# A change to a kernel

A Trainium2 kernel in raw Bass. Each change is traced through the code before it is run; then its result is given, and at the end why.

## The inputs

From the reference program:

~~~python
kernel_name = 'mk_decoder_postln_d1_seqx_r8_d3d1ed'
~~~

The reference program's inputs, by name, type and shape:

~~~text
x: float32 [64, 64, 256]
ctx_2048: float32 [64, 64, 256]
L0_attn_qkv_w: float32 [768, 256]
L0_attn_qkv_b: float32 [768]
L0_attn_out_w: float32 [256, 256]
L0_attn_out_b: float32 [256]
L0_attn_alibi_slopes: float32 [16]
L0_xattn_Wh: float32 [2, 128, 128]
L0_xattn_wg_w: float32 [256, 256]
L0_xattn_wo_w: float32 [256, 256]
L0_xattn_gn_gamma: float32 [256]
L0_xattn_gn_beta: float32 [256]
L0_ffn_gate_w: float32 [64, 256]
L0_ffn_experts_w1: float32 [64, 176, 256]
L0_ffn_experts_w2: float32 [64, 256, 176]
L0_ffn_shared_gate_up: float32 [704, 256]
L0_ffn_shared_down: float32 [256, 352]
~~~

## The kernel

This version passes the check below. Parts that the changes do not touch are left out, as marked.

~~~python
from contextlib import ExitStack
import math
import numpy as np
import concourse.bass as bass
from concourse import mybir
F32 = mybir.dt.float32
BF16 = mybir.dt.bfloat16
I32 = mybir.dt.int32
U32 = mybir.dt.uint32
ACT = mybir.ActivationFunctionType
ALU = mybir.AluOpType
AX = mybir.AxisListType.X
P = 128
B, S, D = 64, 64, 256
T = B * S
NT = T // P
H, HD = 16, 16
VD = HD + 1
RH = 2
E, I, K = 64, 176, 6
# ... lines 21 to 23 left out
SE = (0, P, SH - P)
BLOCKS = T * K // P + E
# ... lines 26 to 33 stand in the diff
ORD = NT + 1
ORDER = [8 * m + 2 * g + par for g in range(4) for m in range(2) for par in range(2)]
LN_EPS, GN_EPS = 1e-5, 1e-3
PAGE = ("need", "start", "filled", "beyond", "taken", "base", "place", "moved", "top")
# ... lines 38 to 41 left out
UW = 2 * (IM + IQ) + 2 * D
QUAD_CREDIT = {"ux_evac": 4, "silu_done": 5, "y_evac": 6}
# ... lines 44 to 50 stand in the diff
        sems = {}
        def sem(name):
            if name not in sems:
                sems[name] = ctx.enter_context(nc.semaphore(name))
            return sems[name]
        def ev(name, t):
            n = PER_TILE.get(name, 1)
            return sem(name), (t + 1 + CREDIT) * n
# ... lines 59 to 67 left out
        def tiles(eng, lags, ways=2):
            deep = -(-max(l for l, _ in lags) // ways) * ways
            for s in range(deep):
                for l, f in lags:
                    if s - l >= 0:
                        f((s - l) // ways, (s - l) % ways)
            with eng.Fori(0, (NT - deep) // ways) as i:
                for r in range(ways):
                    for l, f in lags:
                        f(i + (deep + r - l) // ways, (r - l) % ways)
            for s in range(NT, NT + deep):
                for l, f in lags:
                    if 0 <= s - l < NT:
                        f((s - l) // ways, (s - l) % ways)
        def expert_of(group, v):
            return (group & (E - 1)) + ((group >> (4 + 2 * v)) & 3) if v else group & (E - 1)
        def quad(name, q):
            return sem(name), q + 1 + QUAD_CREDIT[name]
        def quads(eng, lags, looked_up=(), table=None, per=1, top=1 << 12):
            deep = 4
            looped = eng.value_load(looped_n[0:1, 0:1], min_val=T * K // P // 8 - deep // 2, max_val=BLOCKS // 8 - deep // 2)
            def words_of(q):
                return [eng.value_load(table[0:1, bass.ds(q * per + v, 1)], min_val=0, max_val=top - 1) for v in range(per)]
            def run(k_of, wanted, words=None, then=None):
                for s in range(2):
                    word = words[s] if words else None
                    for n, (l, f) in enumerate(lags):
                        if wanted(s - l):
                            k, u = k_of(s - l), (s - l) % 2
                            if f in looked_up:
                                if word is None:
                                    word = words_of(2 * k + u)
                                f(k, u, *word)
                            else:
                                f(k, u)
                        if n == 0 and then is not None:
                            then(s)
            for g in range(deep // 2):
                run(lambda x: (x + 2 * g) // 2, lambda x: x + 2 * g >= 0)
            if looked_up:
                first_q = deep - max(l for l, f in lags if f in looked_up)
                ahead = []
                for n in range(2 * per):
                    reg = eng.alloc_register()
                    ahead.append(reg)
                    eng.reg_load(reg, table[0:1, first_q * per + n:first_q * per + n + 1])
            with eng.Fori(0, looped) as i:
                if looked_up:
                    words = [[eng.snap(ahead[r * per + v], min_val=0, max_val=top - 1) for v in range(per)] for r in range(2)]
                    def load_ahead(s):
                        for n in range(s * per, (s + 1) * per):
                            eng.reg_load(ahead[n], table[0:1, bass.ds(i * (2 * per) + (first_q + 2) * per + n, 1)])
                    run(lambda x: i + (deep + x) // 2, lambda x: True, words, load_ahead)
                else:
# ... lines 122 to 127 stand in the diff
            return consts[name][0]
        first_consts = ("ident", "wht", "wqkv", "bqk", "bv", "kpar", "rel", "causal", "slopes", "wout", "bout",
                        "tri_f")
        kc = "(c p) n -> p c n"
        ident = const("ident", a["ident"], [P, P])
# ... lines 133 to 147 left out
        beta = const("beta", a["beta"], [P, 2])
        wgate = const("wgate", a["gate_t"].rearrange(kc, p=P), [P, 2, E])
        pair = const("pair", a["pair"], [P, P])
        tri_f = const("tri_f", a["tri"], [P, P])
# ... lines 152 to 158 stand in the diff
        ones = sb("ones", [P, P], BF16)
        bqs = sb("bqs", [P, 2])
        m2 = sb("m2", [P, RH, P])
        eps = sb("eps", [P, 2])
# ... lines 163 to 169 stand in the diff
        def part(shape):
            n = math.prod(shape)
# ... lines 172 to 175 left out
        xtall = part([NT, 2, P])
# ... lines 177 to 183 left out
        bias = part([H, S])
# ... lines 185 to 214 left out
        chosen = [sb(f"chosen{u}", [P, E], BF16) for u in range(2)]
        topm = [sb(f"topm{u}", [P, 8]) for u in range(2)]
# ... lines 217 to 224 stand in the diff
        pages = [sb(f"pages{u}", [P, E]) for u in range(2)]
        taken_pages = part([NT, E])
# ... lines 227 to 229 left out
        row = [sb(f"row{u}", [P, ROW]) for u in range(4)]
# ... lines 231 to 243 left out
        packed = sb("packed", [1, BW // 4], I32)
# ... lines 245 to 259 left out
        ur = carve(8, ROW)
        uxt = carve(16, P)
        x_used[0] = NT * 2 * P
        uw = carve(8, UW)
# ... lines 264 to 274 stand in the diff
        ps_q, ps_k = ([psum[:, 0, (2 * m + i) * P:(2 * m + i + 1) * P] for m in range(2)] for i in range(2))
# ... lines 276 to 290 left out
        ps_uy = psum[:, 4:8, 0:D]
        block = ctx.enter_context(nc.Block())
        def rows(t):
            return bass.ds(t * P, P)
        def slot(buf, t):
            names = "bcd"[:len(buf.shape) - 2]
            spaced = " ".join(names)
            return buf[:, bass.ds(t, 1)].rearrange(f"p a {spaced} -> p (a {names[0]}) {' '.join(names[1:])}")
        def load(eng, dst, src, name):
            eng.dma_start(dst, src).then_inc(sem(name), 16)
        def ld(name, k, u, n=1):
            return sem(f"{name}{u}"), 16 * n * (k + 1)
# ... lines 303 to 308 left out
                eng.dma_start(junk[0:1, n:n + 1], a["ident"][0:1, n:n + 1]).then_inc(sem(name), 16)
        def two(stage):
            return lambda k, u: stage(2 * k + u // 2, u % 2)
        primed = [0]
        n_first, n_late = 16 * len(first_consts), 16 * (len(consts) - len(first_consts) + 2)
        def settle(eng):
            eng.sem_inc(sem("waits_passed"), 1)
        @block.sync
        def _(sp):
            for name in first_consts:
                sp.dma_start(consts[name][0][:], consts[name][1]).then_inc(sem("first_consts"), 16)
# ... lines 320 to 322 left out
            sp.wait_ge(sem("zeroed"), 5)
            def load_a(k, u):
                t = 2 * k + u
                sp.wait_ge(*ev("xnb_done", t - 2))
                load(sp, xn[u][:], a["x"][rows(2 * k + u), :], f"xn_ld{u}")
            def fill(k, u):
                for i in range(2):
                    sp.dma_start(listd[bass.ds((2 * (2 * k + u) + i) * FILL * P, FILL * P), :]
                                 .rearrange("(h p) n -> p h n", p=P), zeros[:]).then_inc(sem("filled"), 16)
            tiles(sp, [(0, load_a), (0, fill)])
            def load_b(k, u):
                t = 4 * k + u
                sp.wait_ge(*ev("a_added", t - 4))
                load(sp, cbt[u][:], a["ctx_t"][:, bass.ds(t * P, P)].rearrange("(c p) n -> p c n", p=P), f"cbt_ld{u}")
            tiles(sp, [(0, load_b)], ways=4)
            def load_c(k, u):
# ... lines 339 to 345 stand in the diff
                  .then_inc(sem("w_ld"), 16)
            for i in range(WS):
                if i:
                    sp.wait_ge(sem("w_ld"), 16 * i)
                load_weights(i, i)
            sp.wait_ge(sem("tables"), 1)
            with sp.Fori(1, E // WS) as k:
                for i in range(WS):
                    e = WS * k + i
                    done = sp.value_load(first[0:1, bass.ds(e - WS + 1, 1)], min_val=0, max_val=BLOCKS)
                    sp.wait_ge(sem("w_ld"), 16 * e)
                    settle(sp)
                    sp.wait_ge(sem("w_copied"), done + 4 * CREDIT)
# ... lines 359 to 372 stand in the diff
            credit(pe, "qk_ready", "v_ready", "s_ready", "pt_ready", "o_ready", "ot_ready", "r_ready",
                   "xbt_ready", "mxt_ready", "a_added", "zw_ready", "co_ready", "ct_ready",
                   "cr_ready", "x2t_ready", "lg_ready", "gu_ready", "rank_ready", "sd_ready",
                   "ux_ready", "h_ready", "y_ready")
# ... lines 377 to 381 left out
            def project_v(k, u):
                t = 2 * k + u
                pe.wait_ge(*ld("xt_ld", k, u))
# ... lines 385 to 590 left out
                m.then_inc(sem("y_ready"), 1)
            def b_up(k, u):
                q = 2 * k + u
                pe.wait_ge(*quad("ux_evac", q))
                pe.wait_ge(*quad("silu_done", q - 1))
                pe.wait_ge(*ev("w_copied", q))
# ... lines 597 to 609 left out
            def b_x_t(k, u):
                q = 2 * k + u
                pe.wait_ge(sem(f"ur_ld{u}"), 64 * (k + 1))
                pe.wait_ge(*quad("ux_evac", q - 1))
                for v in range(4):
                    for c in range(2):
                        m = pe.transpose(ps_ux[:, v // 2, (2 * (v % 2) + c) * P:(2 * (v % 2) + c + 1) * P],
                                         ur[:, 4 * u + v, c * P:(c + 1) * P], ident[:])
                m.then_inc(sem("ux_ready"), 1)
            quads(pe, [(3, b_down), (2, b_up), (1, b_x_t)])
        @block.scalar
# ... lines 621 to 627 stand in the diff
            act.wait_ge(sem("bqs_done"), 1)
            act.wait_ge(sem("vbd_zeroed"), 6)
            act.wait_ge(sem("m2_ready"), 1)
            act.activation(m2[:], ps_ot, ACT.Copy).then_inc(sem("m2_done"), 1)
# ... lines 632 to 645 left out
            def norm_apply(name, t, u, src, dst=None):
                act.wait_ge(*ev(name + "_rstd", t))
                _, _, _, _, rs, y = ln[name, u]
                act.activation(y[:] if dst is None else dst, src, ACT.Identity, bias=shift[name, u][1][:],
                               scale=rs[:]).then_inc(sem(name + "_done"), 1)
# ... lines 651 to 690 left out
            def xbt_evac(k, u):
                t = 2 * k + u
                act.wait_ge(*ev("xbt_ready", t))
                act.activation(slot(xtall, t), ps_bt, ACT.Copy).then_inc(sem("xbt_evac"), 1)
            tiles(act, [(0, xbt_evac)])
            def z_evac(k, u):
# ... lines 697 to 699 left out
                act.activation(zt[u][:], ps_z, ACT.Copy).then_inc(sem("z_evac"), 1)
            def w_evac(k, u):
# ... lines 702 to 704 left out
                act.activation(wt[u][:], ps_w, ACT.Relu).then_inc(sem("w_evac"), 1)
            def group_apply(k, u):
# ... lines 707 to 709 left out
                act.activation(ln["gn", u][5][:], ps_co, ACT.Identity, bias=pair_sh[u][:, 0:1],
                               scale=pair_rs[u][:, 0:1]).then_inc(sem("gn_done"), 1)
            def apply2(k, u):
# ... lines 713 to 719 stand in the diff
                               scale=pair_rs[own][:, 1:2]).then_inc(sem("ln2_done"), 1)
            def scale_shift(k, u):
# ... lines 722 to 724 left out
                for c in range(2):
                    q = act.activation(yt[u][:, c, :], ps_ct[:, c, :], ACT.Identity, bias=beta[:, c:c + 1],
                                       scale=gamma[:, c:c + 1])
                q.then_inc(sem("yt_done"), 1)
            def x2t_evac(k, u):
# ... lines 730 to 732 left out
                act.activation(x2t[u][:], ps_x2t, ACT.Copy).then_inc(sem("x2t_evac"), 1)
            def lg_evac(k, u):
# ... lines 735 to 737 left out
                act.activation(lg[u][:, 0:E], ps_lg, ACT.Copy).then_inc(sem("lg_evac"), 1)
            def top6_negative(k, u):
                t = 2 * k + u
                act.wait_ge(*ev("top_done", t))
                act.wait_ge(*ev("wexp_done", t - 2))
                act.activation(ntop[u][:], top[u][:, 0:1], ACT.Copy, scale=-1.0).then_inc(sem("ntop_done"), 1)
# ... lines 744 to 751 stand in the diff
                act.activation(row[u][:, D:D + K], topi[u % 2][:, 0:K], ACT.Copy).then_inc(sem("tope_done"), 1)
            def th_g(k, u):
                t = 2 * k + u
                act.wait_ge(*ev("gu_ready", t))
# ... lines 756 to 762 stand in the diff
            act.wait_ge(*ev("scattered", NT - 1))
# ... lines 764 to 780 stand in the diff
                act.wait_ge(*half("h_ready", q, 0))
# ... lines 782 to 789 left out
            def store_e(k, u):
                t = 4 * k + u
                act.wait_ge(*ev("ln3_done", t))
                act.dma_start(out[rows(t), :], ln["ln3", u][5][:]).then_inc(sem(f"out_st{u}"), 16)
            tiles(act, [(0, apply3), (0, store_e)], ways=4)
            for u in range(4):
                act.wait_ge(sem(f"out_st{u}"), 16 * (NT // 4 + 1))
        @block.gpsimd
        def _(pool):
            pool.memset(eps[:, 0:1], LN_EPS).then_inc(sem("pool_const"), 1)
# ... lines 800 to 807 stand in the diff
            pool.wait_ge(sem("first_consts"), n_first)
            def rstd(name, col, ways=2):
                def stage(k, u):
                    t = ways * k + u
                    _, _, mv, ve, rs, _ = ln[name, u]
                    pool.wait_ge(*ev(name + "_mv", t))
                    pool.tensor_tensor(ve[:], mv[:, 1:2], eps[:, col:col + 1], ALU.add).then_inc(sem(name + "_var"), 1)
                    pool.wait_ge(*ev(name + "_var", t))
                    pool.wait_ge(*ev(name + "_done", t - ways))
                    pool.tensor_tensor(rs[:], ve[:], mhalf[:], ALU.pow)
                    nm, sh_ = shift[name, u]
                    pool.tensor_tensor(nm[:], mv[:, 0:1], minus[:], ALU.mult).then_inc(sem(name + "_pow"), 1)
                    pool.wait_ge(*ev(name + "_pow", t))
                    pool.tensor_tensor(sh_[:], nm[:], rs[:], ALU.mult).then_inc(sem(name + "_rstd"), 1)
                return stage
            def add_bias(k, u):
                t = 2 * k + u
                pool.wait_ge(*ld("xn_ld", k, u))
                pool.wait_ge(*ev("ln1_sum", t - 2))
                pool.tensor_tensor(xnb[u][:], xn[u][:], bout[:], ALU.add).then_inc(sem("xnb_done"), 1)
            tiles(pool, [(0, add_bias), (2, rstd("ln1", 0))])
            pool.wait_ge(sem("filled"), 16 * 2 * NT)
            def pair_rstd(t, u):
# ... lines 831 to 838 left out
                pool.tensor_tensor(pair_sh[u][:], pair_nm[u][:], pair_rs[u][:], ALU.mult).then_inc(sem("pair_done"), 1)
            def pair(k, u):
                pair_rstd(4 * k + u, u % 2)
            def scatter(k, u):
                t = 4 * k + u
                if isinstance(t, int) and t == NT - 3:
                    pair_rstd(NT, NT % 2)
# ... lines 846 to 851 stand in the diff
                                            row[u][:], None).then_inc(sem(f"scatter{u}"), 16)
            def scatter_end(k, u):
                pool.wait_ge(sem(f"scatter{u}"), 16 * K * (k + 1))
# ... lines 855 to 869 stand in the diff
            dve.memset(zeros[:], 0.0).then_inc(sem("zeroed"), 1)
# ... lines 871 to 880 left out
            credit(dve, "k_evac", "s_read", "max_done", "centred", "rinv_done", "o_norm", "ln1_sum",
# ... lines 882 to 889 stand in the diff
                q = dve.scalar_tensor_tensor(bias[:, h, :], rel[:], slopes[:, h:h + 1], causal[:], ALU.mult, ALU.add)
# ... lines 891 to 900 left out
            def norm_mean(name, t, u, ways=2):
                _, st, mv, _, _, _ = ln[name, u]
                dve.wait_ge(*ev(name + "_stat", t))
                dve.wait_ge(*ev(name + "_done", t - ways))
                settle(dve)
                dve.bn_aggr(mv[:], st[:]).then_inc(sem(name + "_mv"), 1)
            def o_inverse(k, u):
# ... lines 908 to 910 left out
                dve.reciprocal(rinv[u][:], ps_o.rearrange("p (h d) -> p h d", d=VD)[:, :, HD]).then_inc(sem("rinv_done"), 1)
# ... lines 912 to 940 left out
            def softmax(k, u):
# ... lines 942 to 950 left out
                dve.tensor_tensor(prob[u][:], prob[u][:], mx[u][:].unsqueeze(2).to_broadcast([P, H, S]),
                                  ALU.subtract).then_inc(sem("centred"), 1)
            tiles(dve, [(0, k_evac), (0, softmax), (3, residual1), (1, o_inverse), (3, sums1), (1, o_norm), (3, mean1)])
            dve.wait_ge(sem("late_consts"), n_late)
            def copy_x1(k, u):
# ... lines 956 to 958 left out
                dve.tensor_copy(xb[u][:], slot(xall, t)).then_inc(sem("xb_done"), 1)
# ... lines 960 to 970 left out
            dve.tensor_tensor(araw[:], ps_ad, decay[:], ALU.mult).then_inc(sem("araw_done"), 1)
# ... lines 972 to 974 left out
            for b in range(2):
                half_ = slice(b * S, (b + 1) * S)
                dve.scalar_tensor_tensor(abd[half_, :, half_], araw[half_, :, :], -1.0, afloor[half_, :, :],
                                         ALU.mult, ALU.max)\
                   .then_inc(sem("abd_done"), 1)
            dve.memset(ones_f[:], 1.0)
# ... lines 981 to 986 stand in the diff
            dve.tensor_scalar(current[:], iota_e[:, 0:E], float(P), None, ALU.mult).then_inc(sem("pages_begun"), 1)
            dve.wait_ge(sem("pages_begun"), 1)
            def pair_in(name, col, ahead):
                def stage(k, u):
# ... lines 991 to 996 left out
                    dve.tensor_scalar(pair_nm[own][:, col:col + 1], mv[:, 0:1], -1.0, None, ALU.mult)                       .then_inc(sem(name + "_nm"), 1)
# ... lines 998 to 1004 left out
            def gated(k, u):
                t = 2 * k + u
                dve.wait_ge(*ev("yt_done", t))
                dve.wait_ge(*ev("w_evac", t))
                dve.wait_ge(*ev("cr_ready", t - 2))
                dve.tensor_tensor(gt[u][:], yt[u][:], wt[u][:], ALU.mult).then_inc(sem("gt_done"), 1)
            def residual2(k, u):
# ... lines 1012 to 1015 left out
                dve.tensor_tensor(r[:], ps_cr, slot(xall, t), ALU.add).then_inc(sem("ln2_sum"), 1)
# ... lines 1017 to 1022 left out
            def top6(k, u):
                t = 2 * k + u
                dve.wait_ge(*ev("lg_evac", t))
                dve.wait_ge(*ev("wexp_done", t - 2))
                settle(dve)
                dve.max(top[u][:], lg[u][:, 0:E]).then_inc(sem("top_done"), 1)
            def top6_only(k, u):
                t = 2 * k + u
                dve.wait_ge(*ev("top_done", t))
                dve.tensor_copy(topm[u][:, 0:K], top[u][:, 0:K]).then_inc(sem("topm_done"), 1)
            def top6_index(k, u):
# ... lines 1034 to 1036 left out
                dve.max_index(topi[u][:], top[u][:], lg[u][:, 0:E]).then_inc(sem("topi_done"), 1)
            def top6_out(k, u):
                t = 2 * k + u
                dve.wait_ge(*ev("topm_done", t))
                settle(dve)
                dve.match_replace(rest[u][:], topm[u][:], lg[u][:], -HUGE).then_inc(sem("rest_done"), 1)
            def top6_mask(k, u):
                t = 2 * k + u
# ... lines 1045 to 1050 stand in the diff
                dve.wait_ge(*paged("filled", t - 1))
                dve.tensor_tensor(offset[:], ps_before, fill[:], ALU.add)
                dve.tensor_tensor(after[:], ps_total, fill[:], ALU.add).then_inc(sem("rank_read"), 1)
            def page_need(k, u):
                dve.wait_ge(*ev("rank_read", 2 * k + u))
                dve.tensor_scalar(need[:], after[:], float(P), float(P), ALU.is_gt, ALU.mult).then_inc(sem("page_steps"), 1)
            def page_start(k, u):
                t = 2 * k + u
                dve.wait_ge(*paged("need", t))
                dve.tensor_tensor_scan(pages[u][:], ones_f[:], need[:], pages[1 - u][:, E - 1:E], ALU.mult, ALU.add)                   .then_inc(sem("page_steps"), 1)
            def page_filled(k, u):
                dve.tensor_tensor(fill[:], after[:], need[:], ALU.subtract).then_inc(sem("page_steps"), 1)
            def page_beyond(k, u):
                dve.wait_ge(*paged("start", 2 * k + u))
                dve.scalar_tensor_tensor(jump[:], offset[:], float(CHOSEN + P), pages[u][:], ALU.is_ge, ALU.mult)                   .then_inc(sem("page_steps"), 1)
            def page_taken(k, u):
                t = 2 * k + u
                dve.scalar_tensor_tensor(slot(taken_pages, t), after[:], float(P), pages[u][:], ALU.is_gt, ALU.mult)                   .then_inc(sem("page_steps"), 1)
            def page_base(k, u):
                t = 2 * k + u
                dve.wait_ge(*paged("beyond", t))
                dve.scalar_tensor_tensor(base[:], current[:], float(P), jump[:], ALU.add, ALU.max).then_inc(sem("page_steps"), 1)
            def page_place(k, u):
                dve.wait_ge(*paged("base", 2 * k + u))
                dve.tensor_tensor(place[:], offset[:], base[:], ALU.add).then_inc(sem("page_steps"), 1)
            def page_moved(k, u):
                t = 2 * k + u
                dve.wait_ge(*paged("taken", t))
                dve.tensor_tensor(current[:], current[:], slot(taken_pages, t), ALU.max).then_inc(sem("page_steps"), 1)
            def page_top(k, u):
# ... lines 1081 to 1083 left out
            def destinations(k, u):
                t = 4 * k + u
                dve.wait_ge(*paged("top", t))
                dve.wait_ge(*ev("scattered", t - 4))
                dve.tensor_scalar(dest[u][:], top_place[:, 0:K], float(-CHOSEN - P), None, ALU.add).then_inc(sem("dest_done"), 1)
            def shared_gate(k, u):
                t = 2 * k + u
                dve.wait_ge(*ev("th_done", t))
                dve.wait_ge(*ev("sh_done", t - 2))
                dve.scalar_tensor_tensor(sg[u], th[u], 1.0, ps_g, ALU.add, ALU.mult).then_inc(sem("sg_done"), 1)
            def shared_mul(k, u):
                t = 2 * k + u
                dve.wait_ge(*ev("sg_done", t))
                dve.wait_ge(*ev("sd_ready", t - 2))
                dve.scalar_tensor_tensor(sh[u], sg[u], 0.5, ps_u, ALU.mult, ALU.mult).then_inc(sem("sh_done"), 1)
            def add_shared(k, u):
                t = 4 * k + u
                dve.wait_ge(*ev("sd_ready", t))
                dve.wait_ge(*ev("ln2_done", t))
# ... lines 1103 to 1109 stand in the diff
                        (2, two(top6_out)), (2, two(top6_mask))], ways=4)
            steps = [0]
            def done(q):
                steps[0] += 1
                q.then_inc(sem("tab"), 1)
                dve.wait_ge(sem("tab"), steps[0])
# ... lines 1116 to 1119 left out
            dve.tensor_scalar(pages_of, count_of[:, NT - 1:NT].to_broadcast([E, E]), 1.0, None, ALU.add)               .then_inc(sem("pages_done"), 1)
# ... lines 1121 to 1127 left out
            dve.scalar_tensor_tensor(own_b, iota_b[0:E, :], starts[:, 0:1], before_b, ALU.is_ge, ALU.subtract)               .then_inc(sem("own_b_done"), 1)
            done(dve.tensor_tensor(hit_pages, hits, taken_of.unsqueeze(1).to_broadcast([E, NT, NT]), ALU.mult))
            done(dve.tensor_reduce(page_list[:, 1:ORD], hit_pages, AX, ALU.add))
            dve.tensor_scalar(page_list[:, 1:ORD], page_list[:, 1:ORD], float(-SPARE * P), None, ALU.add)               .then_inc(sem("page_list_done"), 1)
            dve.tensor_scalar(page_list[:, 0:1], iota_p[0:E, 0:1], float(P), float(-SPARE * P), ALU.mult, ALU.add)               .then_inc(sem("page_list_done"), 1)
# ... lines 1133 to 1135 left out
            dve.scalar_tensor_tensor(found, within, iota_p[0:ORD, 0:1], ps_page, ALU.is_equal, ALU.mult)               .then_inc(sem("found_done"), 1)
# ... lines 1137 to 1143 left out
            for f in (3, 2, 1):
                done(dve.tensor_tensor(steps_f[:], of_group[:, f, :], of_group[:, 0, :], ALU.subtract))
                done(dve.scalar_tensor_tensor(packed_f[:], packed_f[:], 4.0, steps_f[:], ALU.mult, ALU.add))
            done(dve.scalar_tensor_tensor(packed_f[:], packed_f[:], float(E), of_group[:, 0, :], ALU.mult, ALU.add))
            done(dve.tensor_copy(packed[:], packed_f[:]))
            dve.wait_ge(sem("order_ready"), 1)
# ... lines 1150 to 1157 stand in the diff
                dve.wait_ge(*ev("ux_ready", q))
                dve.wait_ge(*half("h_ready", q - 2, 1))
                for b in range(2):
# ... lines 1161 to 1174 stand in the diff
                    e = expert_of(group, v)
# ... lines 1176 to 1214 stand in the diff
    seen = k <= q
    gam = (np.float32(1) - np.float32(2) ** (-5 - np.arange(RH, dtype=np.float32))).astype(np.float32)
    expo = (k - np.arange(S)[:, None]).astype(np.float32)
    dec = np.where(expo[None] <= 0, gam[:, None, None] ** expo[None], 0).astype(np.float32)
    dec = dec / np.sqrt(dec.sum(-1))[:, None, :] / np.sqrt(np.float32(D // RH))
    dec_t = np.tile(dec.transpose(2, 0, 1), (2, 1, 1))
    tok = np.arange(NT)[None, :, None] * P + p[:, None, None]
    return {
# ... lines 1223 to 1227 left out
        "pair": p[:, None] % S == p[None, :] % S,
        "tri": p[:, None] < p[None, :],
# ... lines 1230 to 1236 stand in the diff
           L0_ffn_experts_w1, L0_ffn_experts_w2, L0_ffn_shared_gate_up, L0_ffn_shared_down):
    import concourse.bacc as bacc
    from concourse.bass_utils import run_bass_kernel_spmd
    rows = np.asarray(x).reshape(T, D)
# ... lines 1241 to 1276 left out
~~~

## The check

Each version is built for the chip and then run in the instruction-level simulator with its race detector on. The run must end, and the outputs must be finite and agree with the reference within bounds. A version can fail by a data race, a semaphore race, a deadlock, NaN or inf, wrong values, a read of memory that it has not written, or a refusal by the build. The simulator fills memory that was never written with NaN and refuses most reads of bytes that still belong to an earlier tile.

## Change 1, to the kernel above

~~~diff
--- before.py
+++ after.py
@@ -26,8 +26,11 @@
 FILL = 4
 BW = BLOCKS + 8
 WS = 4
-ROW = D + 2 * K
-NOWHERE = 1 << 20
+ROW = D + 16
+SUMS = 2
+EACH = 4 // SUMS
+PRIMED = 2 * EACH
+SUM_ROWS = T + P
 SPARE = BLOCKS - 1
 HUGE = 3e38
 CHOSEN = 1 << 16
@@ -44,7 +47,7 @@
 CREDIT = 6
 def decoder_layer(nc, a, out):
     listd = nc.dram_tensor("expert_rows", ((BLOCKS + 1) * P, ROW), F32, kind="Internal").ap()
-    yd = nc.dram_tensor("expert_results", (T * K, D), F32, kind="Internal").ap()
+    sums = nc.dram_tensor("expert_sums", (SUMS * SUM_ROWS, D), F32, kind="Internal").ap()
     with ExitStack() as ctx:
         def sb(name, shape, dt=F32):
             return ctx.enter_context(nc.sbuf_tensor(name, shape, dt))
@@ -122,6 +125,8 @@
                     run(lambda x: i + (deep + x) // 2, lambda x: True)
             for g in range(deep // 2):
                 run(lambda x: looped + (deep + x + 2 * g) // 2, lambda x: x + 2 * g < 0)
+        def added(q, v):
+            return sem(f"sum{v % SUMS}"), 16 * (EACH * q + v // SUMS + 1 + PRIMED)
         consts = {}
         def const(name, src, shape, dt=F32):
             consts[name] = (sb("c_" + name, shape, dt), src)
@@ -152,7 +157,8 @@
         iota_e = const("iota_e", a["iota_e"], [P, E + 4])
         iota_b = const("iota_b", a["iota_b"], [P, BW])
         iota_p = const("iota_p", a["iota_p"], [P, 1])
-        places = const("places", a["places"], [P, NT, K])
+        token = const("token", a["token"], [P, NT])
+        aside = const("aside", a["aside"], [P, 4])
         sgu = const("sgu", a["sgu_t"].rearrange(kc, p=P), [P, 2, 2 * SH])
         sdn = sb("c_sdn", [P, SC, D])
         tri = sb("tri", [P, P], BF16)
@@ -163,7 +169,7 @@
         mhalf = sb("mhalf", [P, 1])
         minus = sb("minus", [P, 1])
         zeros = sb("zeros", [P, FILL, ROW])
-        junk = sb("junk", [1, 16])
+        junk = sb("junk", [1, 24])
         xall = sb("xall", [P, NT, D])
         arena = sb("arena", [P, NT * 2 * P + 10816])
         taken = [0]
@@ -217,8 +223,8 @@
         top = [sb(f"top{u}", [P, 8]) for u in range(2)]
         topi = [sb(f"topi{u}", [P, 8], U32) for u in range(2)]
         ntop = [sb(f"ntop{u}", [P, 1]) for u in range(2)]
-        wsum, winv = (sb(n, [P, NT]) for n in ("wsum", "winv"))
-        weights = sb("weights", [P, NT, K])
+        wsum, winv = ([sb(f"{n}{u}", [P, 1]) for u in range(2)] for n in ("wsum", "winv"))
+        wexp = [sb(f"wexp{u}", [P, K]) for u in range(2)]
         pair_ve, pair_nm, pair_rs, pair_sh = ([sb(f"pair_{n}{u}", [P, 2]) for u in range(2)] for n in ("ve", "nm", "rs", "sh"))
         fill, after, offset, need, jump, base, place, current = (
             sb(n, [P, E]) for n in ("fill", "after", "offset", "need", "jump", "base", "place", "current"))
@@ -264,11 +270,13 @@
         uhm = carve(8, P)
         uhr = carve(4, P)
         uy = carve(8, D)
-        uplace = sb("uplace", [P, 4, K])
-        uplace_s = [sb(f"uplace_s{u}", [P, 4]) for u in range(2)]
+        ushare = sb("ushare", [P, 4, K])
+        uweight = [sb(f"uweight{u}", [P, 4]) for u in range(2)]
+        utoken = sb("utoken", [P, 4])
+        utaken = sb("utaken", [P, 4])
         udest = [sb(f"udest{u}", [P, 4], I32) for u in range(2)]
-        y6_flat = xtall[:].rearrange("p t c n -> p (t c n)")[:, 0:4 * K * D].rearrange("p (b n) -> p b n", b=4)
-        y6 = [y6_flat[:, b, :].rearrange("p (k n) -> p k n", k=K) for b in range(4)]
+        part_flat = xtall[:].rearrange("p t c n -> p (t c n)")[:, 0:4 * SUMS * D].rearrange("p (b n) -> p b n", b=4)
+        parts = [part_flat[:, b, :].rearrange("p (a n) -> p a n", a=SUMS) for b in range(4)]
         psum = ctx.enter_context(nc.psum_tensor("psum", [P, 8, 512], F32))
         def bank(i, n=2):
             return psum[:, i, 0:n * P].rearrange("p (c n) -> p c n", c=n)
@@ -339,7 +347,13 @@
                 t = 4 * k + u
                 sp.wait_ge(*ev("zw_ready", t - 4))
                 load(sp, cn[u][:], a["ctx"][rows(t), :], f"cn_ld{u}")
-            tiles(sp, [(0, load_c)], ways=4)
+            sums_by_tile = sums.rearrange("(a t) n -> a t n", a=SUMS)
+            def clear_sums(k, u):
+                sp.dma_start(sums_by_tile[:, rows(4 * k + u), :].rearrange("a p n -> p a n"), zeros[:, 0:SUMS, 0:D])\
+                  .then_inc(sem("sums_cleared"), 16)
+            tiles(sp, [(0, load_c), (0, clear_sums)], ways=4)
+            sp.dma_start(sums_by_tile[:, T:SUM_ROWS, :].rearrange("a p n -> p a n"), zeros[:, 0:SUMS, 0:D])\
+              .then_inc(sem("sums_cleared"), 16)
             sp.wait_ge(*ev("zw_ready", NT - 1))
             def load_weights(e, i):
                 sp.dma_start(ring[:, i, :], a["w_experts"][bass.ds(e, 1)].rearrange("a p n -> (a p) n"))\
@@ -359,14 +373,13 @@
                     settle(sp)
                     load_weights(e, i)
             units = sp.value_load(units_n[0:1, 0:1], min_val=T * K // P // 8, max_val=BLOCKS // 8)
-            for u in range(2):
-                sp.wait_ge(sem(f"y_out{u}"), units * 64 + 16)
+            for v in range(SUMS):
+                sp.wait_ge(sem(f"sum{v}"), units * (32 * EACH) + 16 * PRIMED)
                 settle(sp)
             def load_e(k, u):
                 t = 4 * k + u
                 sp.wait_ge(*ev("ln3_sum", t - 4))
-                load(sp, y6[u].rearrange("p k n -> p (k n)"),
-                     yd.rearrange("(t k) n -> t (k n)", k=K)[rows(t), :], f"y6_ld{u}")
+                load(sp, parts[u], sums_by_tile[:, rows(t), :].rearrange("a p n -> p a n"), f"part_ld{u}")
             tiles(sp, [(0, load_e)], ways=4)
         @block.tensor
         def _(pe):
@@ -621,7 +634,7 @@
         def _(act):
             act.preload_act_table(ACT.Exp)
             credit(act, "v_evac", "ln1_done", "gn_done", "ln2_done", "ln3_done", "q_evac", "exp_done", "pt_evac", "ot_evac", "xbt_evac", "z_evac", "w_evac", "yt_done",
-                   "x2t_evac", "lg_evac", "ntop_done", "wexp_done", "tope_done", "th_done",
+                   "x2t_evac", "lg_evac", "ntop_done", "wexp_done", "tope_done", "weights_done", "th_done",
                    "silu_done", "y_evac")
             act.wait_ge(sem("first_consts"), n_first)
             act.activation(bqs[:], bqk[:, 0:2], ACT.Copy, scale=float(HD) ** -0.5).then_inc(sem("bqs_done"), 1)
@@ -713,7 +726,7 @@
                 t = 4 * k + u
                 act.wait_ge(*ev("scattered", t - 4))
                 act.wait_ge(*ev("xsh_done", t - 4))
-                act.activation(row[u][:, D + K:ROW], slot(places, t), ACT.Copy)
+                act.activation(row[u][:, D + 2 * K:D + 2 * K + 1], token[:, bass.ds(t, 1)], ACT.Copy)
                 act.wait_ge(*ev("pair_done", t + 1))
                 own = (u + 1) % 2
                 act.activation(row[u][:, 0:D], ln["ln2", u % 2][0][:], ACT.Identity, bias=pair_sh[own][:, 1:2],
@@ -744,8 +757,14 @@
             def w_exp(k, u):
                 t = 2 * k + u
                 act.wait_ge(*ev("ntop_done", t))
-                act.activation(slot(weights, t), top[u][:, 0:K], ACT.Exp, bias=ntop[u][:],
-                               accum_out=wsum[:, bass.ds(t, 1)]).then_inc(sem("wexp_done"), 1)
+                act.wait_ge(*ev("weights_done", t - 2))
+                act.activation(wexp[u][:], top[u][:, 0:K], ACT.Exp, bias=ntop[u][:],
+                               accum_out=wsum[u][:]).then_inc(sem("wexp_done"), 1)
+            def row_weights(k, u):
+                t = 4 * k + u
+                act.wait_ge(*ev("winv_done", t))
+                act.activation(row[u][:, D + K:D + 2 * K], wexp[u % 2][:], ACT.Copy, scale=winv[u % 2][:, 0:1])\
+                   .then_inc(sem("weights_done"), 1)
             def top6_float(k, u):
                 t = 4 * k + u
                 act.wait_ge(*ev("topi_done", t))
@@ -756,7 +775,7 @@
                 act.wait_ge(*ev("sg_done", t - 2))
                 act.activation(th[u], ps_g, ACT.Tanh, scale=0.5).then_inc(sem("th_done"), 1)
             tiles(act, [(1, two(group_apply)), (2, apply2), (0, two(z_evac)), (3, two(top6_negative)), (1, two(scale_shift)),
-                        (0, two(w_evac)), (3, two(w_exp)), (3, top6_float), (3, two(th_g)), (2, two(x2t_evac)),
+                        (0, two(w_evac)), (3, two(w_exp)), (3, top6_float), (3, two(th_g)), (3, row_weights), (2, two(x2t_evac)),
                         (2, two(lg_evac))], ways=4)
             act.preload_act_table(ACT.Silu)
             act.wait_ge(sem("tables"), 1)
@@ -764,17 +783,21 @@
             def load_rows(k, u, *pages_of_two):
                 q = 2 * k + u
                 act.wait_ge(*ev("ux_ready", q - 2))
-                act.wait_ge(*ev("uplace_done", q - 2))
+                act.wait_ge(*ev("ushare_done", q - 2))
+                act.wait_ge(*ev("utoken_done", q - 2))
                 settle(act)
                 for v in range(4):
                     word = pages_of_two[v // 2]
                     page = word >> 8 if v % 2 else word & 255
                     act.dma_start(ur[:, 4 * u + v, :], listd[bass.ds(page * P, P), :]).then_inc(sem(f"ur_ld{u}"), 16)
             def y_evac(k, u):
-                act.wait_ge(*ev("y_ready", 2 * k + u))
-                act.wait_ge(sem(f"y_out{u}"), 64 * k + 16)
-                act.activation(uy[:, 4 * u:4 * u + 2, :], ps_uy[:, 0:2, :], ACT.Copy)
-                act.activation(uy[:, 4 * u + 2:4 * u + 4, :], ps_uy[:, 2:4, :], ACT.Copy).then_inc(sem("y_evac"), 1)
+                q = 2 * k + u
+                act.wait_ge(*ev("y_ready", q))
+                act.wait_ge(*ev("uweight_done", q))
+                for v in range(4):
+                    act.wait_ge(*added(q - 2, v))
+                    m = act.activation(uy[:, 4 * u + v, :], ps_uy[:, v, :], ACT.Copy, scale=uweight[u][:, v:v + 1])
+                m.then_inc(sem("y_evac"), 1)
             def silu(k, u):
                 q = 2 * k + u
                 act.wait_ge(*ev("y_ready", q - 2))
@@ -800,8 +823,8 @@
             pool.memset(eps[:, 1:2], GN_EPS).then_inc(sem("pool_const"), 1)
             pool.memset(mhalf[:], -0.5).then_inc(sem("pool_const"), 1)
             pool.memset(minus[:], -1.0).then_inc(sem("pool_const"), 1)
-            for h in range(2):
-                pool.dma_start(junk[0:1, 12 + h:13 + h], a["ident"][0:1, h:h + 1]).then_inc(sem(f"y_out{h}"), 16)
+            for h in range(SUMS * PRIMED):
+                pool.dma_start(junk[0:1, 12 + h:13 + h], a["ident"][0:1, h:h + 1]).then_inc(sem(f"sum{h % SUMS}"), 16)
             pool.wait_ge(sem("pool_const"), 4)
             credit(pool, "xnb_done", "ln1_rstd", "ln3_rstd", "scattered", "ln1_var", "ln3_var", "ln1_pow", "ln3_pow",
                    "pair_pow", "pair_done")
@@ -846,6 +869,7 @@
                 pool.wait_ge(*ev("ln2_done", t))
                 pool.wait_ge(*ev("dest_done", t))
                 pool.wait_ge(*ev("tope_done", t))
+                pool.wait_ge(*ev("weights_done", t))
                 settle(pool)
                 for j in range(K):
                     pool.indirect_dma_start(listd, bass.IndirectOffsetOnAxis(ap=dest[u][:, j:j + 1], axis=0),
@@ -855,15 +879,17 @@
                 pool.sem_inc(sem("scattered"), 1)
             tiles(pool, [(1, pair), (4, scatter), (5, scatter_end)], ways=4)
             pool.wait_ge(sem("tables"), 1)
-            def scatter_result(k, u):
+            pool.wait_ge(sem("sums_cleared"), 16 * (NT + 1))
+            def add_result(k, u):
                 q = 2 * k + u
                 pool.wait_ge(*ev("udest_done", q))
                 pool.wait_ge(*quad("y_evac", q))
-                settle(pool)
                 for v in range(4):
-                    pool.indirect_dma_start(yd, bass.IndirectOffsetOnAxis(ap=udest[u][:, v:v + 1], axis=0), uy[:, 4 * u + v, :],
-                                            None, bounds_check=T * K - 1, oob_is_err=False).then_inc(sem(f"y_out{u}"), 16)
-            quads(pool, [(3, scatter_result)])
+                    pool.wait_ge(*added(q - (v < SUMS), (v - SUMS) % 4))
+                    settle(pool)
+                    pool.indirect_dma_start(sums, bass.IndirectOffsetOnAxis(ap=udest[u][:, v:v + 1], axis=0), uy[:, 4 * u + v, :],
+                                            None, compute_op=ALU.add).then_inc(sem(f"sum{v % SUMS}"), 16)
+            quads(pool, [(3, add_result)])
             tiles(pool, [(0, rstd("ln3", 0, 4))], ways=4)
         @block.vector
         def _(dve):
@@ -882,8 +908,8 @@
                    "ln1_stat", "ln1_mv", "mxt_evac", "gn_stat", "gn_mv", "gt_done",
                    "ln2_sum", "ln2_stat", "ln2_mv", "top_done", "topi_done",
                    "gn_nm", "ln2_nm", "topm_done", "rest_done", "mask_done", "page_steps",
-                   "rank_read", "dest_done", "sg_done", "sh_done", "xsh_done", "xb_done", "ux_evac", "w_copied",
-                   "udest_done", "uplace_done", "uplaces_done", "ln3_sum", "ln3_stat", "ln3_mv")
+                   "winv_done", "rank_read", "dest_done", "sg_done", "sh_done", "xsh_done", "xb_done", "ux_evac", "w_copied",
+                   "udest_done", "ushare_done", "utoken_done", "uweight_done", "utaken_done", "ln3_sum", "ln3_stat", "ln3_mv")
             dve.wait_ge(sem("first_consts"), n_first)
             dve.scalar_tensor_tensor(tri[:], ident[:], float(CHOSEN), tri_f[:], ALU.mult, ALU.add).then_inc(sem("zeroed"), 1)
             for h in range(H):
@@ -981,6 +1007,8 @@
             for u in range(2):
                 dve.memset(lg[u][:, E:E + 2], HUGE)
                 dve.memset(topm[u][:, K:8], HUGE)
+                for h in range(2):
+                    dve.memset(row[2 * u + h][:, D + 2 * K:ROW], 0.0)
                 dve.memset(pair_ve[u][:], 1.0)
                 dve.memset(pair_nm[u][:], 0.0)
             dve.memset(pages[1][:], float((E - 1) * P))
@@ -1045,6 +1073,11 @@
                 dve.wait_ge(*ev("rest_done", t))
                 dve.wait_ge(*ev("rank_ready", t - 2))
                 dve.tensor_scalar(chosen[u][:], rest[u][:, 0:E], -HUGE / 2, None, ALU.is_le).then_inc(sem("mask_done"), 1)
+            def weight_sum(k, u):
+                t = 2 * k + u
+                dve.wait_ge(*ev("wexp_done", t))
+                dve.wait_ge(*ev("weights_done", t - 2))
+                dve.reciprocal(winv[u][:], wsum[u][:]).then_inc(sem("winv_done"), 1)
             def page_offsets(k, u):
                 t = 2 * k + u
                 dve.wait_ge(*ev("rank_ready", t))
@@ -1103,7 +1136,7 @@
                 dve.tensor_tensor(slot(xall, t), ps_sd, row[u][:, 0:D], ALU.add).then_inc(sem("xsh_done"), 1)
             tiles(dve, [(5, add_shared), (3, two(page_offsets)), (3, two(page_need)), (1, two(gated)), (3, two(page_start)),
                         (3, two(page_filled)), (3, two(page_beyond)), (3, two(page_taken)), (3, two(page_base)),
-                        (3, two(page_place)), (3, two(page_moved)), (3, two(page_top)), (3, destinations),
+                        (3, two(page_place)), (3, two(page_moved)), (3, two(page_top)), (3, destinations), (3, two(weight_sum)),
                         (3, two(shared_gate)), (1, two(residual2)), (0, two(group_sums)), (3, two(shared_mul)),
                         (1, two(sums2)), (0, two(group_mean)), (2, two(top6)), (0, pair_in("gn", 0, 0)), (1, two(mean2)),
                         (2, two(top6_only)), (2, two(top6_index)), (1, pair_in("ln2", 1, 1)),
@@ -1150,8 +1183,6 @@
             done(dve.tensor_scalar(order_f[:], ps_order[0:1, :], 1.0 / P, float(SPARE), ALU.mult, ALU.add))
             by_two = order_f[:].rearrange("p (g f) -> p f g", f=2)
             done(dve.scalar_tensor_tensor(order[:], by_two[:, 1, :], 256.0, by_two[:, 0, :], ALU.mult, ALU.add))
-            done(dve.reciprocal(winv[:], wsum[:]))
-            done(dve.tensor_tensor(weights[:], weights[:], winv[:].unsqueeze(2).to_broadcast([P, NT, K]), ALU.mult))
             dve.sem_inc(sem("tables"), 1)
             def ux_evac(k, u):
                 q = 2 * k + u
@@ -1161,14 +1192,19 @@
                     m = dve.tensor_copy(uxt[:, 8 * u + 4 * b:8 * u + 4 * b + 4, :],
                                         ps_ux[:, b, :].rearrange("p (c n) -> p c n", c=4))
                 m.then_inc(sem("ux_evac"), 1)
-            def place_mul(k, u, group):
+            def block_share(k, u, group):
                 dve.wait_ge(sem(f"ur_ld{u}"), 64 * (k + 1))
-                dve.wait_ge(*ev("uplaces_done", 2 * k + u - 1))
+                dve.wait_ge(*ev("uweight_done", 2 * k + u - 1))
                 for v in range(4):
                     e = expert_of(group, v)
-                    m = dve.scalar_tensor_tensor(uplace[:, v, :], ur[:, 4 * u + v, D:D + K], iota_e[:, bass.ds(e, 1)],
-                                                 ur[:, 4 * u + v, D + K:ROW], ALU.is_equal, ALU.mult)
-                m.then_inc(sem("uplace_done"), 1)
+                    m = dve.scalar_tensor_tensor(ushare[:, v, :], ur[:, 4 * u + v, D:D + K], iota_e[:, bass.ds(e, 1)],
+                                                 ur[:, 4 * u + v, D + K:D + 2 * K], ALU.is_equal, ALU.mult)
+                m.then_inc(sem("ushare_done"), 1)
+            def block_token(k, u):
+                dve.wait_ge(sem(f"ur_ld{u}"), 64 * (k + 1))
+                dve.wait_ge(*ev("utaken_done", 2 * k + u - 1))
+                dve.tensor_scalar(utoken[:], ur[:, 4 * u:4 * u + 4, D + 2 * K], aside[:, 0:1], None, ALU.subtract)\
+                   .then_inc(sem("utoken_done"), 1)
             def copy_weights(k, u, group):
                 dve.wait_ge(*ev("y_ready", 2 * k + u - 2))
                 for v in range(4):
@@ -1176,39 +1212,44 @@
                     dve.wait_ge(sem("w_ld"), 16 * e + 16)
                     dve.tensor_copy(uw[:, 4 * u + v, :], ring[:, bass.ds(e & (WS - 1), 1), :].rearrange("p a n -> p (a n)"))\
                        .then_inc(sem("w_copied"), 1)
-            def place_sum(k, u):
+            def block_weight(k, u):
                 q = 2 * k + u
-                dve.wait_ge(*ev("uplace_done", q))
-                dve.wait_ge(*ev("udest_done", q - 2))
-                dve.tensor_reduce(uplace_s[u][:], uplace[:], AX, ALU.add).then_inc(sem("uplaces_done"), 1)
-            def place_int(k, u):
-                dve.wait_ge(*ev("uplaces_done", 2 * k + u))
-                dve.wait_ge(sem(f"y_out{u}"), 64 * k + 16)
-                dve.tensor_scalar(udest[u][:], uplace_s[u][:], float(NOWHERE), None, ALU.add)\
-                   .then_inc(sem("udest_done"), 1)
-            quads(dve, [(2, ux_evac), (1, place_mul), (1, place_sum), (1, copy_weights), (2, place_int)],
-                  (copy_weights, place_mul), packed)
-            def add_slot(j):
+                dve.wait_ge(*ev("ushare_done", q))
+                dve.wait_ge(*quad("y_evac", q - 2))
+                dve.tensor_reduce(uweight[u][:], ushare[:], AX, ALU.add).then_inc(sem("uweight_done"), 1)
+            def block_taken(k, u):
+                q = 2 * k + u
+                dve.wait_ge(*ev("uweight_done", q))
+                dve.wait_ge(*ev("utoken_done", q))
+                dve.scalar_tensor_tensor(utaken[:], uweight[u][:], 0.0, utoken[:], ALU.is_gt, ALU.mult)\
+                   .then_inc(sem("utaken_done"), 1)
+            def block_dest(k, u):
+                q = 2 * k + u
+                dve.wait_ge(*ev("utaken_done", q))
+                for v in range(4):
+                    dve.wait_ge(*added(q - 2, v))
+                settle(dve)
+                dve.tensor_tensor(udest[u][:], utaken[:], aside[:], ALU.add).then_inc(sem("udest_done"), 1)
+            quads(dve, [(2, ux_evac), (1, block_share), (1, block_token), (1, block_weight), (1, copy_weights),
+                        (1, block_taken), (2, block_dest)], (copy_weights, block_share), packed)
+            def add_part(j):
                 def stage(k, u):
                     t = 4 * k + u
                     r = ln["ln3", u][0]
                     if j == 0:
-                        dve.wait_ge(*ld("y6_ld", k, u))
+                        dve.wait_ge(*ld("part_ld", k, u))
                         dve.wait_ge(*ev("ln3_done", t - 4))
                     else:
-                        dve.wait_ge(sem(f"e_chain{u % 2}"), (K - 1) * (2 * k + u // 2) + j)
-                    dve.scalar_tensor_tensor(r[:], y6[u][:, j, :], weights[:, bass.ds(t, 1), j:j + 1]
-                                             .rearrange("p a k -> p (a k)"), r[:] if j else slot(xall, t),
-                                             ALU.mult, ALU.add)\
-                       .then_inc(sem(f"e_chain{u % 2}" if j < K - 1 else "ln3_sum"), 1)
+                        dve.wait_ge(sem(f"e_chain{u % 2}"), (SUMS - 1) * (2 * k + u // 2) + j)
+                    dve.tensor_tensor(r[:], parts[u][:, j, :], r[:] if j else slot(xall, t), ALU.add)\
+                       .then_inc(sem(f"e_chain{u % 2}" if j < SUMS - 1 else "ln3_sum"), 1)
                 return stage
             def sums3(k, u):
                 dve.wait_ge(*ev("ln3_sum", 4 * k + u))
                 norm_sums("ln3", 4 * k + u, u, ln["ln3", u][0][:])
             def mean3(k, u):
                 norm_mean("ln3", 4 * k + u, u, 4)
-            tiles(dve, [(2, sums3), (0, add_slot(0)), (1, add_slot(3)), (2, mean3), (0, add_slot(1)), (1, add_slot(4)),
-                        (0, add_slot(2)), (1, add_slot(5))], ways=4)
+            tiles(dve, [(2, sums3), (0, add_part(0)), (1, add_part(1)), (2, mean3)], ways=4)
 def _shape_constants():
     p = np.arange(P)
     q, k = p[:, None] % S, np.arange(S)[None, :]
@@ -1230,7 +1271,8 @@
         "iota_b": np.broadcast_to(np.arange(BW), (P, BW)),
         "iota_p": p[:, None],
         "iota_e": np.broadcast_to(np.arange(E + 4), (P, E + 4)),
-        "places": tok * K + np.arange(K) - NOWHERE,
+        "token": tok[:, :, 0],
+        "aside": T + p[:, None] + np.arange(4)[None, :] % SUMS * SUM_ROWS,
     }
 def kernel(x, ctx_2048, L0_attn_qkv_w, L0_attn_qkv_b, L0_attn_out_w, L0_attn_out_b, L0_attn_alibi_slopes,
            L0_xattn_Wh, L0_xattn_wg_w, L0_xattn_wo_w, L0_xattn_gn_gamma, L0_xattn_gn_beta, L0_ffn_gate_w,
~~~

### Trace

1. Hunks in order.
 - Constants: ROW 268→272, SUMS=2, EACH=2, PRIMED=4, SUM_ROWS=4224.
 - DRAM `yd` becomes `sums` (8448×256); `added(q, v)` is a wait on `sum0`/`sum1`.
 - `places` becomes `token` and `aside`; `junk` grows to 24.
 - `weights` becomes `wexp[u]`; `wsum`/`winv` have two buffers.
 - `uplace*` becomes `ushare`, `uweight[u]`, `utoken`, `utaken`; `y6` becomes `parts`.
 - SP: `clear_sums`, final waits on `sum{v}`, load of two parts.
 - ACT: token copy, `w_exp`, `row_weights`, `load_rows` waits, scaled `y_evac`.
 - Pool: eight priming DMAs, scatter wait on `weights_done`, accumulating `add_result`.
 - DVE: row memsets, `weight_sum`, `block_*` stages, `add_part`.

2. Destination arithmetic. `aside[p, v] = 4096 + p + (v%2)*4224`, and `utoken = token - 4096 - p`. For a row with weight > 0, `utaken + aside = token + (v%2)*4224`; otherwise it is a spare row at 4096+p of that copy. The greatest row is 4224+4223=8447, inside 8448. One block belongs to one expert, so its tokens are distinct, and the spare rows differ by partition. The Trainium skill requires unique indices in one indirect scatter, and the intended values meet that.

3. Are accumulates into one copy serialized? For v=0, `added(q-1, 2)` gives 16(2(q-1)+1+1+4)=16(2q+4). Issued so far on `sum0` are 4 primes and 2q adds, so this is the full count. For v=2, `added(q, 0)` gives 16(2q+5), again all of them. v=1 and v=3 mirror this on `sum1`. Each add waits for its predecessor in the same copy, as the skill's warning on accumulating DMAs demands.

4. Clearing and end counts. `clear_sums` issues 32 DMAs plus one for rows 4096 to 4223; Pool waits `16 * (NT + 1)`, equal to 33 DMAs. At the end SP waits `units * 64 + 64`. With units=32 there are 64 quads and 128 adds per copy: 2048+64. It agrees.

5. Priming. Four DMAs per semaphore are in flight, with no wait between them. `added(q-2, v)` at q=0, v=0 is 16·(-4+0+1+4)=16; at v=2 it is 32; at q=1, 48 and 64. The waits at 16, 32 and 48 name partial counts of the four DMAs. No data depends on which prime lands, since nothing reads `junk` in the printed lines. But as a semaphore question it stays open: the kernel's own `w_ld` loads are serialized with `sp.wait_ge(sem("w_ld"), 16 * i)`, so a checker may object. It is a possible fault.

6. ACT and DVE row fields. `row_weights` waits `winv_done`, whose producer waits `wexp_done`; `w_exp` waits `weights_done(t-2)`, guarding both `wexp[u]` and `wsum[u]`. `weight_sum` waits `weights_done(t-2)` for `winv[u]`. The memset of row[256+12:272] precedes the DVE work on which the gn path of ACT depends, so the token copy, two tile steps later, follows it. The scatter waits `weights_done` and `ln2_done`, covering the whole row. Whether `top6_float`, ahead of `row_weights`, waits for the old scatter is in lines left out.

7. `y_evac`. It waits `uweight_done(q)` and `added(q-2, v)` for the old uy. Scale is a [P,1] SBUF pointer, legal on ScalarE. `block_weight(q)` waits `y_evac(q-2)` before rewriting `uweight[u]`. No cycle: uweight depends only on ur and on quad q-2.

8. DVE schedule by hand. The list is `(2, ux_evac), (1, block_share), (1, block_token), (1, block_weight), (1, copy_weights), (1, block_taken), (2, block_dest)`. In `run` every stage at step s is called with quad s - l, in list order.
 - s=1: share(0), token(0), weight(0), copy(0), taken(0).
 - s=2: ux_evac(0), share(1), token(1), weight(1), copy(1), taken(1), dest(0).
 - s=3: ux_evac(1), share(2), …, taken(2), dest(1).
 
 `ushare` and `utoken` are used within the same step, so one buffer is enough; `uweight` has two.

9. Is one `utaken` enough? `utaken = sb("utaken", [P, 4])` is single. In step 2, taken(1) writes it before dest(0) reads it. `block_token` waits `utaken_done(q-1)`, which shows that taken(0) finished, not that dest(0) read it. So dest(0) reads bytes that belong to quad 1: quad 0's results would be sent to quad 1's tokens. The removed code kept `uplace_s[u]` in two buffers for exactly this lag of 1 against 2.

10. Which ordering does that read have? dest(0) waits `utaken_done(0)`, count 0+1+6=7, met by taken(0). taken(1) raises the count to 8, which dest(0) does not await. The waits on `added(-2, v)` are fed by Pool's priming DMAs and say nothing of taken(1). So taken(1)'s write and dest(0)'s read of `utaken` sit next to each other on VectorE with no semaphore between. The Trainium skill states that the pipeline drain does not make a same-engine read-after-write safe without a semaphore. The kernel itself waits after each such write, for instance in `done` and in `block_taken`. Every later step repeats this: in a middle trip taken(q+1) precedes dest(q).

11. Remaining places. `parts` needs 4·2·256=2048 floats of `xtall`, less than the 6144 used before. `add_part(1)` waits e_chain at 1·(2k+u//2)+1: u=0 gives 2k+1, u=2 gives 2k+2, each count matching its own predecessor. `tensor_tensor` operands are SBUF. These close.

12. Weighing. The certain fault is `utaken`: an unordered write and read on every schedule, first between taken(1) and dest(0). If the pair were not reported, the scatter destinations would be another block's and the values would be wrong; the partial-count priming waits are a further possible report as a semaphore race. The forecast is that the race detector reports a data race on `utaken`.

Verdict before the run: it fails with a data race (chance of passing: 4 in 100).

### Result

The version failed with a data race.

~~~text
RaceCondition: Single-core race (core 0)
READ(utaken) without proper synchronization with prior op WRITE(utaken) which is DVE instruction #1481, but this READ is only synchronized with DVE instructions through #1476.
Prior Instruction I-6258 : DVE TensorScalarPtr wait:S[utoken_done]>=8 out=[dt.float32@utaken_set:[[4, 128], [1, 4]]] in=[dt.float32@uweight1_set:[[4, 128], [1, 4]], 0, dt.float32@utoken_set:[[4, 128], [1, 4]]] op0=AluOpType.is_gt reverse0=False op1=AluOpType.mult reverse1=False apply_transpose=False is_tensor_scalar_addr=False is_scalar_tensor_tensor=True is_tensor_tensor_scan=False negate_second_output=False  update:S[utaken_done]++1
Current Instruction I-6265 : DVE TensorTensor out=[dt.int32@udest0_set:[[4, 128], [1, 4]]] in=[dt.float32@utaken_set:[[4, 128], [1, 4]], dt.float32@c_aside_set:[[4, 128], [1, 4]]] op=AluOpType.add  update:S[udest_done]++1
~~~

## Trying a fix

Steps 9 and 10 found this fault. The WRITE, #1481 with `utoken_done` at 8 and `uweight1`, is `block_taken` of quad 1; the READ into `udest0` is `block_dest` of quad 0. A repair needs `utaken` per parity, and a rewrite that waits for `block_dest` of quad q-2.

~~~diff
--- before.py
+++ after.py
@@ -274,5 +274,5 @@
         uweight = [sb(f"uweight{u}", [P, 4]) for u in range(2)]
         utoken = sb("utoken", [P, 4])
-        utaken = sb("utaken", [P, 4])
+        utaken = [sb(f"utaken{u}", [P, 4]) for u in range(2)]
         udest = [sb(f"udest{u}", [P, 4], I32) for u in range(2)]
         part_flat = xtall[:].rearrange("p t c n -> p (t c n)")[:, 0:4 * SUMS * D].rearrange("p (b n) -> p b n", b=4)
@@ -1222,5 +1222,6 @@
                 dve.wait_ge(*ev("uweight_done", q))
                 dve.wait_ge(*ev("utoken_done", q))
-                dve.scalar_tensor_tensor(utaken[:], uweight[u][:], 0.0, utoken[:], ALU.is_gt, ALU.mult)\
+                dve.wait_ge(*ev("udest_done", q - 2))
+                dve.scalar_tensor_tensor(utaken[u][:], uweight[u][:], 0.0, utoken[:], ALU.is_gt, ALU.mult)\
                    .then_inc(sem("utaken_done"), 1)
             def block_dest(k, u):
@@ -1230,5 +1231,5 @@
                     dve.wait_ge(*added(q - 2, v))
                 settle(dve)
-                dve.tensor_tensor(udest[u][:], utaken[:], aside[:], ALU.add).then_inc(sem("udest_done"), 1)
+                dve.tensor_tensor(udest[u][:], utaken[u][:], aside[:], ALU.add).then_inc(sem("udest_done"), 1)
             quads(dve, [(2, ux_evac), (1, block_share), (1, block_token), (1, block_weight), (1, copy_weights),
                         (1, block_taken), (2, block_dest)], (copy_weights, block_share), packed)
~~~

Quad 1 now writes the other buffer, and `utaken_done` at q covers the buffer that `block_dest` reads. The new wait on `udest_done` at q - 2 names an instruction issued one step earlier on VectorE, so it adds no cycle. Four more floats per partition should fit. The risk is a hidden fault: accumulates in flight on the two copies, or the partial counts of the unordered priming DMAs, although `block_dest` of quad 0 had already passed such waits without a report. Chance of passing: 66 in 100.

The patched version passed the check.

The run confirms that the race on `utaken` is gone and that no second fault shows; the patched version was not run on a chip. The patch cures the fault and keeps the whole change. "A repair needs … a rewrite that waits" overstates: `block_taken` already waits `utoken_done` of q, whose instruction the same in-order queue issues after `block_dest` of q-2. The extra wait on `udest_done` is redundant and orders nothing new.

## Why change 1 failed

One buffer served two lags, so quad 1's write was issued before quad 0's read. The rule behind the report is the Trainium skill's: VectorE's drain does not make a same-engine read-after-write safe without a semaphore. Before the change, `uplace_s[u]` held each parity apart, and `place_sum` waited `udest_done` of q-2 before a rewrite.

A wait for count 8 alone would order the pair but leave quad 1's values in place.

A chip could be harmed: in program order quad 0's results are added to rows chosen for quad 1, and only a stale read could hide it. That harm is not run.

The trace in hindsight. Steps 8 to 10 decided it: the lag table, the one buffer, and count 7 against 8.

Step 6 is false in "is in lines left out": `top6_float` is printed whole and waits only `topi_done`. The old scatter is covered by `apply2` one step earlier on the same engine, through `act.wait_ge(*ev("scattered", t - 4))`.

Step 7 is too narrow in "only on ur and on quad q-2": `block_share`, which feeds `block_weight`, also waits `uweight_done` of quad q-1. That is an earlier quad, so there is still no cycle.

Step 10 is false in "Every later step repeats this": in the step of the last quad's `block_dest` no `block_taken` is issued, since no quad follows.

The doubt in step 5, partial counts 16, 32 and 48 on the priming DMAs, is settled for this check: the patched version keeps those lines and passed. Their data goes to `junk`, which no printed line reads.

To carry over. When stages of a software pipeline are rewritten, compare the writer's and reader's lags for each scratch buffer. If the writer for q+1 is issued before the reader for q, one buffer is too few, and a wait for q's count does not cover the newer write.
